# Ordering the shared transposed-activation buffer between the scalar engine and GpSimd in a fused ViT, window-attention and MoE-LSTM kernel

A Trainium2 kernel in raw Bass, reviewed for correctness before it was run.

## The reference

~~~python
import numpy as np
import jax
import jax.numpy as jnp
def _softmax(x, axis=-1):
    return jax.nn.softmax(x, axis=axis)
def _gelu(x):
    return jax.nn.gelu(x, approximate=True)
def _silu(x):
    return jax.nn.silu(x)
def _sigmoid(x):
    return jax.nn.sigmoid(x)
def _layernorm(x, axis=-1, eps=1e-05):
    m = jnp.mean(x, axis=axis, keepdims=True)
    v = jnp.var(x, axis=axis, keepdims=True)
    return (x - m) / jnp.sqrt(v + eps)
def _scatter_add(tgt, idx, src, axis=0):
    return tgt.at[idx].add(src)
def _segment_sum(src, seg, n):
    return jax.ops.segment_sum(src, seg, n)
kernel_name = 'mk_vit_tower_d1_tok_img512_r4_8607b3'
def setup_inputs(seed: int=0):
    np.random.seed(seed)
    _w = jnp.asarray
    def _rec_inputs():
        import jax
        import jax.numpy as jnp
        _rk = jax.random.key(seed)
        x = -0.000356955 + 1 * jax.random.normal(jax.random.fold_in(_rk, 1), (128, 3, 64, 64), jnp.float32)
        return x
    x = _rec_inputs()
    def _L0_tok_setup():
        import jax, jax.numpy as jnp
        import numpy as np
        key = jax.random.key(seed)
        k1, k2, k3 = jax.random.split(key, 3)
        B, C, H, W = (128, 3, 224, 224)
        E, p = (128, 16)
        K = C * p * p
        img = jax.random.normal(k1, (B, C, H, W), dtype=jnp.float32)
        w = jax.random.normal(k2, (E, K), dtype=jnp.float32) * (1.0 / np.sqrt(K))
        b = jax.random.normal(k3, (E,), dtype=jnp.float32)
        return {'img': img, 'w': w, 'b': b, 'patch_size': p}
    _L0_tok_all = _L0_tok_setup()
    _L0_tok_in = {k: v for k, v in _L0_tok_all.items() if k in ('w', 'b')}
    del _L0_tok_all
    def _L0_attn_setup():
        import jax, jax.numpy as jnp
        import numpy as np
        NUM_HEADS = 8
        WINDOW_SIZES = (9, 17)
        key = jax.random.key(seed)
        k1, k2, k3 = jax.random.split(key, 3)
        B, N, C = (2, 512, 128)
        x = jax.random.normal(k1, (B, N, C), dtype=jnp.float32)
        qkv_w = jax.random.normal(k2, (3 * C, C), dtype=jnp.float32) * C ** (-0.5)
        proj_w = jax.random.normal(k3, (C, C), dtype=jnp.float32) * C ** (-0.5)
        proj_b = jnp.zeros((C,), dtype=jnp.float32)
        return {'x': x, 'qkv_w': qkv_w, 'proj_w': proj_w, 'proj_b': proj_b}
    _L0_attn_all = _L0_attn_setup()
    _L0_attn_in = {k: v for k, v in _L0_attn_all.items() if k in ('qkv_w', 'proj_w', 'proj_b')}
    del _L0_attn_all
    def _L0_ffn_setup():
        import jax, jax.numpy as jnp
        import numpy as np
        S, B, I, O, H, E, K = (128, 32, 128, 128, 128, 8, 2)
        def _expert(x_seq, Wi, Wh, b, Wo, bo):
            Bsz = x_seq.shape[1]
            Hd = Wh.shape[0]
            def step(carry, xt):
                h, c = carry
                gates = xt @ Wi + h @ Wh + b
                i_, f_, g_, o_ = jnp.split(gates, 4, axis=-1)
                c = jax.nn.sigmoid(f_) * c + jax.nn.sigmoid(i_) * jnp.tanh(g_)
                h = jax.nn.sigmoid(o_) * jnp.tanh(c)
                return ((h, c), h @ Wo + bo)
            init = (jnp.zeros((Bsz, Hd), x_seq.dtype), jnp.zeros((Bsz, Hd), x_seq.dtype))
            _, ys = jax.lax.scan(step, init, x_seq)
            return ys
        key = jax.random.key(seed)
        ks = jax.random.split(key, 6)
        s = 0.02
        return {'x': jax.random.normal(ks[0], (S, B, I), dtype=jnp.float32), 'router_w': jax.random.normal(ks[1], (I, E), dtype=jnp.float32) * s, 'router_b': jnp.zeros((E,), dtype=jnp.float32), 'Wi': jax.random.normal(ks[2], (E, I, 4 * H), dtype=jnp.float32) * s, 'Wh': jax.random.normal(ks[3], (E, H, 4 * H), dtype=jnp.float32) * s, 'b': jnp.zeros((E, 4 * H), dtype=jnp.float32), 'Wo': jax.random.normal(ks[4], (E, H, O), dtype=jnp.float32) * s, 'bo': jnp.zeros((E, O), dtype=jnp.float32)}
    _L0_ffn_all = _L0_ffn_setup()
    _L0_ffn_in = {k: v for k, v in _L0_ffn_all.items() if k in ('router_w', 'router_b', 'Wi', 'Wh', 'b', 'Wo', 'bo')}
    del _L0_ffn_all
    return {'x': x, 'L0_tok_w': _L0_tok_in['w'], 'L0_tok_b': _L0_tok_in['b'], 'L0_attn_qkv_w': _L0_attn_in['qkv_w'], 'L0_attn_proj_w': _L0_attn_in['proj_w'], 'L0_attn_proj_b': _L0_attn_in['proj_b'], 'L0_ffn_router_w': _L0_ffn_in['router_w'], 'L0_ffn_router_b': _L0_ffn_in['router_b'], 'L0_ffn_Wi': _L0_ffn_in['Wi'], 'L0_ffn_Wh': _L0_ffn_in['Wh'], 'L0_ffn_b': _L0_ffn_in['b'], 'L0_ffn_Wo': _L0_ffn_in['Wo'], 'L0_ffn_bo': _L0_ffn_in['bo']}
def reference(x, L0_tok_w, L0_tok_b, L0_attn_qkv_w, L0_attn_proj_w, L0_attn_proj_b, L0_ffn_router_w, L0_ffn_router_b, L0_ffn_Wi, L0_ffn_Wh, L0_ffn_b, L0_ffn_Wo, L0_ffn_bo):
    import jax
    import jax.numpy as jnp
    def _L0_tok_ref(img, w, b, patch_size):
        import jax, jax.numpy as jnp
        import numpy as np
        B, C, H, W = img.shape
        p = patch_size
        Hp, Wp = (H // p, W // p)
        S = Hp * Wp
        patches = img.reshape(B, C, Hp, p, Wp, p)
        patches = patches.transpose(0, 2, 4, 1, 3, 5).reshape(B, S, C * p * p)
        out = jnp.einsum('bsk,ek->bse', patches, w) + b
        return out
    def _L0_attn_ref(x, qkv_w, proj_w, proj_b):
        import jax, jax.numpy as jnp
        import numpy as np
        NUM_HEADS = 8
        WINDOW_SIZES = (9, 17)
        B, N, C = x.shape
        H = NUM_HEADS
        D = C // H
        qkv = (x @ qkv_w.T).reshape(B, N, 3, H, D)
        q = qkv[:, :, 0].transpose(0, 2, 1, 3)
        k = qkv[:, :, 1].transpose(0, 2, 1, 3)
        v = qkv[:, :, 2].transpose(0, 2, 1, 3)
        scale = D ** (-0.5)
        scores = jnp.einsum('bhnd,bhmd->bhnm', q, k) * scale
        idx = jnp.arange(N)
        dist = jnp.abs(idx[:, None] - idx[None, :])
        max_neg = -jnp.finfo(scores.dtype).max
        out = jnp.zeros_like(q)
        for ws in WINDOW_SIZES:
            mask = dist <= ws // 2
            masked = jnp.where(mask[None, None], scores, max_neg)
            attn = jax.nn.softmax(masked, axis=-1)
            out = out + jnp.einsum('bhnm,bhmd->bhnd', attn, v)
        out = out / len(WINDOW_SIZES)
        out = out.transpose(0, 2, 1, 3).reshape(B, N, C)
        return out @ proj_w.T + proj_b
    def _L0_ffn_ref(x, router_w, router_b, Wi, Wh, b, Wo, bo):
        import jax, jax.numpy as jnp
        import numpy as np
        S, B, I, O, H, E, K = (128, 32, 128, 128, 128, 8, 2)
        def _expert(x_seq, Wi, Wh, b, Wo, bo):
            Bsz = x_seq.shape[1]
            Hd = Wh.shape[0]
            def step(carry, xt):
                h, c = carry
                gates = xt @ Wi + h @ Wh + b
                i_, f_, g_, o_ = jnp.split(gates, 4, axis=-1)
                c = jax.nn.sigmoid(f_) * c + jax.nn.sigmoid(i_) * jnp.tanh(g_)
                h = jax.nn.sigmoid(o_) * jnp.tanh(c)
                return ((h, c), h @ Wo + bo)
            init = (jnp.zeros((Bsz, Hd), x_seq.dtype), jnp.zeros((Bsz, Hd), x_seq.dtype))
            _, ys = jax.lax.scan(step, init, x_seq)
            return ys
        S_, B_, I_ = x.shape
        N = S_ * B_
        flat_x = x.reshape(N, I_)
        logits = flat_x @ router_w + router_b
        top_vals, top_idx = jax.lax.top_k(logits, K)
        rw = jax.nn.softmax(top_vals, axis=1)
        mask = (top_idx.T[:, None, :] == jnp.arange(E)[None, :, None]).astype(x.dtype)
        expert_x = (mask[..., None] * flat_x[None, None]).reshape(K, E, S_, B_, I_)
        run_e = jax.vmap(_expert, in_axes=(0, 0, 0, 0, 0, 0))
        run_ke = jax.vmap(run_e, in_axes=(0, None, None, None, None, None))
        out = run_ke(expert_x, Wi, Wh, b, Wo, bo)
        out = out.reshape(K, E, N, -1)
        y = jnp.einsum('ken,nk,keno->no', mask, rw, out)
        return y.reshape(S_, B_, -1)
    h = _L0_tok_ref(x, L0_tok_w, L0_tok_b, 16)
    h = h + _L0_attn_ref(_layernorm(h, axis=-1), L0_attn_qkv_w, L0_attn_proj_w, L0_attn_proj_b)
    h = h + _L0_ffn_ref(_layernorm(h, axis=-1), L0_ffn_router_w, L0_ffn_router_b, L0_ffn_Wi, L0_ffn_Wh, L0_ffn_b, L0_ffn_Wo, L0_ffn_bo)
    return h
_drawn_inputs = setup_inputs
def setup_inputs(seed=0):
    import zlib
    import numpy as np
    out = dict(_drawn_inputs(seed))
    spreads = {'L0_attn_proj_b': (0.0, 0.1),
     'L0_ffn_router_b': (0.0, 0.293),
     'L0_ffn_b': (0.0, 0.8),
     'L0_ffn_bo': (0.0, 0.1)}
    factors = {'L0_ffn_Wi': 8.0, 'L0_ffn_Wh': 8.0, 'L0_ffn_Wo': 6.974}
    for name, (base, spread) in spreads.items():
        noise = np.random.default_rng([zlib.crc32(name.encode()), seed]).standard_normal(out[name].shape)
        drawn = base * np.exp(spread * noise) if base else spread * noise
        out[name] = jnp.asarray(drawn.astype(out[name].dtype))
    for name, factor in factors.items():
        out[name] = (out[name] * factor).astype(out[name].dtype)
    return out
~~~

## The kernel before

This version failed with a data race:

~~~text
RaceCondition: Single-core race (core 0)
WRITE(xnT) without proper synchronization with prior op READ(xnT) which is Pool instruction #7, but this WRITE is only synchronized with Pool instructions through #4.
Prior Instruction I-1368 :  PL TensorCopy out=[dt.float32@xT_set:R[Pool_tmp_1373][[2048, 128], [1, 512]]] in=[dt.float32@xnT_set:[[512, 128], [1, 512]]]  update:S[xT_kept]++1
Current Instruction I-700 : ACT Activation wait:S[xn_tr]>=R[Activation_tmp_695] out=[dt.float32@xnT_set:[[512, 128], [1, 512]]] in=[dt.float32@bank2_set:[[512, 128], [1, 512]], 0, 1, 0] func=ActivationFunctionType.Copy  update:S[xnT_ready]++1
~~~

~~~python
from contextlib import ExitStack
import concourse.bass as bass
from concourse import mybir
ALU = mybir.AluOpType
ACT = mybir.ActivationFunctionType
AX_X = mybir.AxisListType.X
F32 = mybir.dt.float32
I32 = mybir.dt.int32
P = 128
IMAGES = 128
PATCHES = 16
TOKENS = IMAGES * PATCHES
KCH = 6
HEADS, DH = 8, 16
EXPERTS, TOPK = 8, 2
GATES = 4 * P
ROW_TILES = 4
SUPER = ROW_TILES * P
NSUPER = TOKENS // SUPER
LN_EPS = 1e-5
RSQRT_GUESS = float(0x5F3759DF)
NEWTON = 3
BIG = 3.0e38
SEQ = EXPERTS * TOPK * PATCHES
HALF = SEQ // 2
UNROLL = 4
BODIES = IMAGES // UNROLL
C_IDENT = 0
C_BAND = 128
C_OWN = 160
C_RANK = 166
C_COLS = 174
def vit_moe_lstm_kernel(nc, patches, tok_w, tok_b, qkv_w, proj_w, proj_b, router_w, router_b,
                        w_in, w_hid, gate_b, w_out, out_b, consts, out):
    with ExitStack() as ctx:
        def sb(name, shape, dt=F32):
            return ctx.enter_context(nc.sbuf_tensor(name, shape, dt))
        def sem(name):
            return ctx.enter_context(nc.semaphore(name))
        banks = [ctx.enter_context(nc.psum_tensor(f"bank{i}", [P, 512], F32)) for i in range(4)]
        quad = ctx.enter_context(nc.psum_tensor("quad", [P, 4, 512], F32))
        lowq = None
        cst = sb("cst", [P, C_COLS])
        ident = cst[:, C_IDENT:C_IDENT + P]
        tokw = sb("tokw", [P, KCH, P])
        tokb = sb("tokb", [P, 1])
        qkvw = sb("qkvw", [P, 3, P])
        projw = sb("projw", [P, P])
        projb = sb("projb", [P, P])
        rw_sb = sb("rw_sb", [P, EXPERTS])
        rb_sb = sb("rb_sb", [P, EXPERTS])
        wi = sb("wi", [P, EXPERTS, GATES])
        wh = sb("wh", [P, EXPERTS, GATES])
        wo = sb("wo", [P, EXPERTS, P])
        bo2 = sb("bo2", [2 * EXPERTS, P])
        h2 = sb("h2", [P, NSUPER * ROW_TILES, P])
        xT = sb("xT", [P, TOKENS])
        ckT = sb("ckT", [2 * SEQ // PATCHES, TOKENS])
        mix = sb("mix", [P, EXPERTS, TOKENS])
        w0 = mix[:, 0, :]
        w0b = mix[:, 1, :]
        pt = sb("pt", [P, KCH, SUPER])
        hT = sb("hT", [P, SUPER])
        h1 = sb("h1", [P, ROW_TILES, P])
        xc = sb("xc", [P, ROW_TILES, P])
        sq = sb("sq", [P, ROW_TILES, P])
        xn = sb("xn", [P, ROW_TILES, P])
        xnT = sb("xnT", [P, SUPER])
        qT = sb("qT", [P, SUPER])
        kx = sb("kx", [P, 2, SUPER])
        vt = sb("vt", [P, ROW_TILES, P])
        s_a = sb("s_a", [P, 512])
        s_b = sb("s_b", [P, 512])
        s_e = sb("s_e", [P, 512])
        s_p = sb("s_p", [P, 512])
        ax = sb("ax", [P, 32, 32])
        axT = sb("axT", [P, 32, 32])
        oT = sb("oT", [P, SUPER])
        st = sb("st", [P, 8, 32])
        sti = sb("sti", [P, ROW_TILES], I32)
        lg = sb("lg", [P, 6, ROW_TILES, EXPERTS])
        ck = sb("ck", [P, ROW_TILES, P])
        xm = sb("xm", [P, 2, SEQ])
        hs = sb("hs", [P, 2, SEQ])
        gt = sb("gt", [P, 2, 6 * P])
        prod = sb("prod", [P, 2, 2 * P])
        thc = sb("thc", [P, 2, P])
        hc = sb("hc", [P, SEQ])
        mst = sb("mst", [P, 2, 2 * SEQ])
        cst_s = sb("cst_s", [P, 2, 2 * SEQ])
        yT = pt[:, 0, :]
        scr_c = nc.dram_tensor("scr_c", [IMAGES, 16, PATCHES], F32).ap()
        scr_m = nc.dram_tensor("scr_m", [IMAGES, 16, PATCHES], F32).ap()
        names = """const_in w_small_in w_big_in w0_in bias_in w_ready patches_in embedded hT_ready h1_tr xn_ready
            xn_tr xnT_ready qkv_ready q_copied v_copied kx_ready scores_ready even_ready odd_ready exp_ready shifted axT_ready
            heads_ready oT_ready proj_ready xn2_ready xn2_tr xn2T_ready xT_kept router_ready gap_ready gexp_ready
            ck_ready ck_tr ckT_ready scr_stored dve_done pool_done act_done shift_ready
            xm_ready hc_done zeroed ones_ready tiles_open
            yT_psum yT_ready y_tr y_ready y_out""".split()
        S = {n: sem(n) for n in names}
        pair = {n: [sem(f"{n}{g}") for g in range(2)] for n in
                "gates_ready t_ready c_ready tr_ready thc_ready h_ready m_in c_in prod_ready".split()}
        block = ctx.enter_context(nc.Block())
        patches_v = patches.rearrange("(c p) n -> p c n", p=P)
        out_v = out.rearrange("(t p) c -> p t c", p=P)
        @block.sync
        def _(sp):
            sp.dma_start(cst[:, :], consts).then_inc(S["const_in"], 16)
            sp.dma_start(tokw[:, :, :], tok_w.rearrange("(c p) n -> p c n", p=P)).then_inc(S["w_small_in"], 16)
            sp.dma_start(tokb[:, :], tok_b).then_inc(S["w_small_in"], 16)
            sp.dma_start(pt[:, :, :], patches_v[:, :, 0:SUPER]).then_inc(S["patches_in"], 16)
            sp.dma_start(qkvw[:, :, :], qkv_w.rearrange("p (t n) -> p t n", t=3)).then_inc(S["w_small_in"], 16)
            sp.dma_start(projw[:, :], proj_w).then_inc(S["w_small_in"], 16)
            sp.dma_start(projb[:, :], proj_b.partition_broadcast(P)).then_inc(S["w_small_in"], 16)
            sp.dma_start(rw_sb[:, :], router_w).then_inc(S["w_small_in"], 16)
            sp.dma_start(rb_sb[:, :], router_b.partition_broadcast(P)).then_inc(S["w_small_in"], 16)
            sp.dma_start(wi[:, :, :], w_in.rearrange("e p n -> p e n")).then_inc(S["w_big_in"], 16)
            sp.dma_start(wh[:, :, :], w_hid.rearrange("e p n -> p e n")).then_inc(S["w_big_in"], 16)
            for half, dst in enumerate((w0, w0b)):
                sp.dma_start(dst.rearrange("p (e n) -> p e n", n=GATES),
                             w_in[4 * half:4 * half + 4, 0, :].partition_broadcast(P)).then_inc(S["w_big_in"], 16)
            sp.dma_start(wo[:, :, :], w_out.rearrange("e p n -> p e n")).then_inc(S["w_big_in"], 16)
            sp.dma_start(bo2[:, :], out_b).then_inc(S["w_big_in"], 16)
            sp.wait_ge(S["shift_ready"], 1)
            sp.dma_start(wi[0:1, :, :], gate_b.rearrange("e n -> (e n)").partition_broadcast(1)
                         .rearrange("o (e n) -> o e n", e=EXPERTS)).then_inc(S["bias_in"], 16)
            def store_routing(i):
                for r, scr in ((0, scr_c), (16, scr_m)):
                    sp.dma_start(scr[bass.ds(i * 32, 32), :, :].rearrange("s k b -> k s b"),
                                 ckT[r:r + 16, bass.ds(i * SUPER, SUPER)].rearrange("k (s b) -> k s b", b=PATCHES)
                                 ).then_inc(S["scr_stored"], 16)
            with sp.Fori(0, NSUPER - 1) as i:
                sp.wait_ge(S["embedded"], i + 1)
                sp.dma_start(pt[:, :, :], patches_v[:, :, bass.ds((i + 1) * SUPER, SUPER)]
                             ).then_inc(S["patches_in"], 16)
                sp.wait_ge(S["ckT_ready"], i + 1)
                store_routing(i)
            sp.wait_ge(S["ckT_ready"], NSUPER)
            store_routing(NSUPER - 1)
            sp.wait_ge(S["scr_stored"], 32 * NSUPER)
            def load_masks(j, half):
                src = scr_m[bass.ds(j * UNROLL + 2 * half, 2), :, :].rearrange("s k b -> (s k b)")
                sp.dma_start(mst[1:P, half, :], src.partition_broadcast(P - 1)).then_inc(pair["m_in"][half], 16)
            def load_weights(j, half):
                src = scr_c[bass.ds(j * UNROLL + 2 * half, 2), :, :].rearrange("s k b -> (s k b)")
                sp.dma_start(cst_s[:, half, :], src.partition_broadcast(P)).then_inc(pair["c_in"][half], 16)
            for half in range(2):
                load_masks(0, half)
                load_weights(0, half)
            with sp.Fori(0, BODIES - 1) as j:
                sp.wait_ge(S["xm_ready"], j * UNROLL + 2)
                load_masks(j + 1, 0)
                sp.wait_ge(S["xm_ready"], j * UNROLL + 4)
                load_masks(j + 1, 1)
                sp.wait_ge(S["hc_done"], j * UNROLL + 2 + 2)
                load_weights(j + 1, 0)
                sp.wait_ge(S["hc_done"], j * UNROLL + 4 + 2)
                load_weights(j + 1, 1)
            with sp.Fori(0, NSUPER) as w:
                sp.wait_ge(S["y_ready"], w + 1)
                rows = bass.ds(w * ROW_TILES, ROW_TILES)
                sp.dma_start(out_v[:, rows, :], h2[:, rows, :]).then_inc(S["y_out"], 16)
            sp.wait_ge(S["y_out"], 16 * NSUPER)
        @block.tensor
        def _(pe):
            pe.wait_ge(S["const_in"], 16)
            pe.wait_ge(S["w_small_in"], 16 * 7)
            with pe.Fori(0, NSUPER) as i:
                pe.wait_ge(S["patches_in"], (i + 1) * 16)
                for c in range(KCH):
                    m = pe.matmul(banks[0][:, :], tokw[:, c, :], pt[:, c, :], start=c == 0, stop=c == KCH - 1)
                m.then_inc(S["embedded"], 1)
                pe.wait_ge(S["hT_ready"], i + 1)
                for t in range(ROW_TILES):
                    m = pe.transpose(banks[1][:, t * P:(t + 1) * P], hT[:, t * P:(t + 1) * P], ident)
                m.then_inc(S["h1_tr"], 1)
                pe.wait_ge(S["xn_ready"], i + 1)
                for t in range(ROW_TILES):
                    m = pe.transpose(banks[2][:, t * P:(t + 1) * P], xn[:, t, :], ident)
                m.then_inc(S["xn_tr"], 1)
                pe.wait_ge(S["xnT_ready"], i + 1)
                pe.matmul(banks[0][:, :], qkvw[:, 0, :], xnT[:, :], start=True, stop=True)
                pe.matmul(banks[1][:, :], qkvw[:, 1, :], xnT[:, :], start=True, stop=True)
                for t in range(ROW_TILES):
                    m = pe.matmul(banks[2][:, t * P:(t + 1) * P], xnT[:, t * P:(t + 1) * P], qkvw[:, 2, :],
                                  start=True, stop=True)
                m.then_inc(S["qkv_ready"], 1)
                pe.wait_ge(S["q_copied"], i + 1)
                pe.wait_ge(S["kx_ready"], i + 1)
                pe.sem_inc(S["tiles_open"])
                for t in range(ROW_TILES):
                    for c in range(4):
                        for j in range(4):
                            tok = slice(t * P + 32 * j, t * P + 32 * j + 32)
                            m = pe.matmul(quad[32 * j:32 * j + 32, c, t * 64:(t + 1) * 64],
                                          qT[32 * c:32 * c + 32, tok], kx[32 * c:32 * c + 32, :, tok],
                                          start=True, stop=True)
                m.then_inc(S["scores_ready"], 1)
                pe.wait_ge(S["axT_ready"], i + 1)
                pe.wait_ge(S["v_copied"], i + 1)
                pe.sem_inc(S["tiles_open"])
                for t in range(ROW_TILES):
                    for j in range(4):
                        for c in range(4):
                            b0 = c * 8 + t * 2
                            m = pe.matmul(banks[j][32 * c:32 * c + 32, t * 64:(t + 1) * 64],
                                          vt[32 * j:32 * j + 32, t, 32 * c:32 * c + 32],
                                          axT[32 * j:32 * j + 32, b0:b0 + 2, :], start=True, stop=True)
                m.then_inc(S["heads_ready"], 1)
                pe.wait_ge(S["oT_ready"], i + 1)
                for t in range(ROW_TILES):
                    m = pe.matmul(quad[:, 0, t * P:(t + 1) * P], oT[:, t * P:(t + 1) * P], projw[:, :],
                                  start=True, stop=True)
                m.then_inc(S["proj_ready"], 1)
                pe.wait_ge(S["xn2_ready"], i + 1)
                for t in range(ROW_TILES):
                    m = pe.transpose(quad[:, 1, t * P:(t + 1) * P], xn[:, t, :], ident)
                m.then_inc(S["xn2_tr"], 1)
                pe.wait_ge(S["xn2T_ready"], i + 1)
                for t in range(ROW_TILES):
                    m = pe.matmul(quad[:, 2, t * EXPERTS:(t + 1) * EXPERTS], xnT[:, t * P:(t + 1) * P], rw_sb[:, :],
                                  start=True, stop=True)
                m.then_inc(S["router_ready"], 1)
                pe.wait_ge(S["ck_ready"], i + 1)
                for t in range(ROW_TILES):
                    m = pe.transpose(quad[:, 3, t * P:(t + 1) * P], ck[:, t, :], ident)
                m.then_inc(S["ck_tr"], 1)
            def gates(g, par):
                return banks[2 * g + par]
            def from_inputs(g, s, par):
                pe.wait_ge(S["xm_ready"], s + 1)
                for q in range(4):
                    e = 4 * g + q
                    pe.matmul(gates(g, par)[32 * q:32 * q + 32, :], xm[:, par, 32 * e:32 * e + 32], wi[:, e, :],
                              start=True, stop=False)
            def from_hidden(g, s, par):
                pe.wait_ge(pair["h_ready"][g], s + 1)
                for q in range(4):
                    e = 4 * g + q
                    m = pe.matmul(gates(g, par)[32 * q:32 * q + 32, :], hs[:, 1 - par, 32 * e:32 * e + 32],
                                  wh[:, e, :], start=False, stop=True)
                m.then_inc(pair["gates_ready"][g], 1)
            def turn(g, s):
                pe.wait_ge(pair["t_ready"][g], s + 1)
                pe.transpose(quad[:, g, 0:P], gt[:, g, 3 * P:4 * P], ident)
                pe.wait_ge(pair["c_ready"][g], s + 1)
                pe.transpose(quad[:, g, P:2 * P], gt[:, g, 4 * P:5 * P], ident).then_inc(pair["tr_ready"][g], 1)
            pe.wait_ge(S["w_ready"], 1)
            pe.wait_ge(S["ckT_ready"], NSUPER)
            from_inputs(0, 0, 0)
            from_inputs(1, 0, 0)
            from_hidden(0, 0, 0)
            def steps(base, last):
                for u in range(UNROLL):
                    s, par = base + u, u % 2
                    end = last and u == UNROLL - 1
                    if not end:
                        from_inputs(0, s + 1, 1 - par)
                    from_hidden(1, s, par)
                    turn(0, s)
                    if not end:
                        from_inputs(1, s + 1, 1 - par)
                        from_hidden(0, s + 1, 1 - par)
                    turn(1, s)
            with pe.Fori(0, BODIES - 1) as j:
                steps(j * UNROLL, False)
            steps((BODIES - 1) * UNROLL, True)
            pe.wait_ge(S["hc_done"], IMAGES + 2)
            pe.wait_ge(S["pool_done"], 1)
            with pe.Fori(0, NSUPER) as w:
                for e in range(EXPERTS):
                    pe.matmul(banks[0][:, :], wo[:, e, :], mix[:, e, bass.ds(w * SUPER, SUPER)],
                              start=e == 0, stop=False)
                pe.matmul(banks[0][:, :], bo2[:, :], ckT[0:2 * EXPERTS, bass.ds(w * SUPER, SUPER)],
                          start=False, stop=True).then_inc(S["yT_psum"], 1)
                pe.wait_ge(S["yT_ready"], w + 1)
                for t in range(ROW_TILES):
                    m = pe.transpose(banks[1][:, t * P:(t + 1) * P], pt[:, 0, t * P:(t + 1) * P], ident)
                m.then_inc(S["y_tr"], 1)
        @block.scalar
        def _(act):
            act.wait_ge(S["w_small_in"], 16 * 7)
            with act.Fori(0, NSUPER) as i:
                act.wait_ge(S["embedded"], i + 1)
                act.activation(hT[:, :], banks[0][:, :], ACT.Identity, bias=tokb[:, 0:1]).then_inc(S["hT_ready"], 1)
                act.wait_ge(S["xn_tr"], i + 1)
                act.activation(xnT[:, :], banks[2][:, :], ACT.Copy).then_inc(S["xnT_ready"], 1)
                act.wait_ge(S["qkv_ready"], i + 1)
                act.activation(qT[:, :], banks[0][:, :], ACT.Copy).then_inc(S["q_copied"], 1)
                act.activation(vt[:, :, :].rearrange("p t c -> p (t c)"), banks[2][:, :], ACT.Copy
                               ).then_inc(S["v_copied"], 1)
                act.wait_ge(S["even_ready"], i + 1)
                act.activation(s_e[:, :].rearrange("p (c r k) -> p c r k", c=4, k=PATCHES),
                               quad[:, :, 0:256].rearrange("p c (r i k) -> p c r i k", i=2, k=PATCHES)[:, :, :, 1, :],
                               ACT.Identity, scale=cst[:, C_OWN + 3:C_OWN + 4]).then_inc(S["odd_ready"], 1)
                for w in range(2):
                    act.wait_ge(S["shifted"], i * 2 + (w + 1))
                    act.activation(s_e[:, :], s_b[:, :], ACT.Exp).then_inc(S["exp_ready"], 1)
                act.wait_ge(S["xn2_tr"], i + 1)
                act.activation(xnT[:, :], quad[:, 1, :], ACT.Copy).then_inc(S["xn2T_ready"], 1)
                act.wait_ge(S["gap_ready"], i + 1)
                act.activation(st[:, 7, 0:4], st[:, 6, 0:4], ACT.Exp).then_inc(S["gexp_ready"], 1)
                act.wait_ge(S["ck_tr"], i + 1)
                act.activation(ckT[:, bass.ds(i * SUPER, SUPER)], quad[0:32, 3, :], ACT.Copy
                               ).then_inc(S["ckT_ready"], 1)
            def gate_tanh(g, s, par):
                act.wait_ge(pair["gates_ready"][g], s + 1)
                act.activation(gt[:, g, 0:GATES], banks[2 * g + par][:, :], ACT.Tanh).then_inc(pair["t_ready"][g], 1)
            def cell_tanh(g, s):
                act.wait_ge(pair["tr_ready"][g], s + 1)
                act.activation(thc[:, g, :], quad[:, g, P:2 * P], ACT.Tanh, scale=0.5
                               ).then_inc(pair["thc_ready"][g], 1)
            gate_tanh(0, 0, 0)
            def steps(base, last):
                for u in range(UNROLL):
                    s, par = base + u, u % 2
                    cell_tanh(0, s)
                    gate_tanh(1, s, par)
                    cell_tanh(1, s)
                    if not (last and u == UNROLL - 1):
                        gate_tanh(0, s + 1, 1 - par)
            with act.Fori(0, BODIES - 1) as j:
                steps(j * UNROLL, False)
            steps((BODIES - 1) * UNROLL, True)
            with act.Fori(0, NSUPER) as w:
                act.wait_ge(S["yT_psum"], w + 1)
                act.activation(yT, banks[0][:, :], ACT.Copy).then_inc(S["yT_ready"], 1)
        @block.vector
        def _(dve):
            done = S["dve_done"]
            def chain(base):
                count = [0]
                def own(ins):
                    count[0] += 1
                    ins.then_inc(done, 1)
                    dve.wait_ge(done, base + count[0])
                return own, count
            own, count = chain(0)
            own(dve.memset(ck[:, :, :], 0.0))
            dve.wait_ge(S["w_big_in"], 16 * 6)
            own(dve.tensor_tensor(wi[:, 0:4, :].rearrange("p e n -> p (e n)"),
                                  wi[:, 0:4, :].rearrange("p e n -> p (e n)"), w0, ALU.subtract))
            dve.tensor_tensor(wi[:, 4:8, :].rearrange("p e n -> p (e n)"),
                              wi[:, 4:8, :].rearrange("p e n -> p (e n)"), w0b, ALU.subtract
                              ).then_inc(S["shift_ready"], 1)
            own(dve.tensor_scalar(bo2[:, :], bo2[:, :], 2.0, None, ALU.mult))
            own(dve.tensor_scalar(wh[:, :, 0:2 * P], wh[:, :, 0:2 * P], 0.25, None, ALU.mult))
            own(dve.tensor_scalar(wh[:, :, 2 * P:3 * P], wh[:, :, 2 * P:3 * P], 0.5, None, ALU.mult))
            own(dve.tensor_scalar(wh[:, :, 3 * P:], wh[:, :, 3 * P:], 0.25, None, ALU.mult))
            dve.wait_ge(S["shift_ready"], 1)
            dve.wait_ge(S["bias_in"], 16)
            own(dve.tensor_scalar(wi[:, :, 0:2 * P], wi[:, :, 0:2 * P], 0.5, None, ALU.mult))
            own(dve.tensor_scalar(wi[:, :, 3 * P:], wi[:, :, 3 * P:], 0.5, None, ALU.mult))
            dve.memset(gt[:, :, 4 * P:], 0.0).then_inc(S["w_ready"], 1)
            dve.memset(hs[:, :, 0:HALF], 0.0).then_inc(pair["h_ready"][0], 1)
            dve.memset(hs[:, :, HALF:], 0.0).then_inc(pair["h_ready"][1], 1)
            dve.wait_ge(S["w_ready"], 1)
            setup = count[0]
            def rows(a):
                return a.unsqueeze(2).to_broadcast([P, ROW_TILES, P])
            def layernorm(own, src):
                own(dve.tensor_reduce(st[:, 0, 0:4], src, AX_X, ALU.add))
                own(dve.tensor_scalar(st[:, 1, 0:4], st[:, 0, 0:4], 1.0 / P, None, ALU.mult))
                own(dve.tensor_tensor(xc[:, :, :], src, rows(st[:, 1, 0:4]), ALU.subtract))
                own(dve.tensor_tensor(sq[:, :, :], xc[:, :, :], xc[:, :, :], ALU.mult))
                own(dve.tensor_reduce(st[:, 2, 0:4], sq[:, :, :], AX_X, ALU.add))
                own(dve.tensor_scalar(st[:, 3, 0:4], st[:, 2, 0:4], 1.0 / P, LN_EPS, ALU.mult, ALU.add))
                var, root, z, w = st[:, 3, 0:4], st[:, 4, 0:4], st[:, 5, 0:4], st[:, 5, 8:12]
                own(dve.tensor_scalar(sti[:, 0:4], st[:, 3, 0:4].bitcast(I32), 1, None, ALU.logical_shift_right))
                own(dve.tensor_scalar(root.bitcast(I32), sti[:, 0:4], -1.0, RSQRT_GUESS, ALU.mult, ALU.add))
                for _ in range(NEWTON):
                    own(dve.scalar_tensor_tensor(out=z, in0=root, scalar=-0.5, in1=root, op0=ALU.mult,
                                                 op1=ALU.mult))
                    own(dve.tensor_tensor(w, z, var, ALU.mult))
                    own(dve.scalar_tensor_tensor(out=root, in0=w, scalar=1.5, in1=root, op0=ALU.add, op1=ALU.mult))
                return dve.tensor_tensor(xn[:, :, :], xc[:, :, :], rows(st[:, 4, 0:4]), ALU.mult)
            def keys(a):
                return a.rearrange("p (r k) -> p r k", k=PATCHES)
            def own_col(n):
                return cst[:, C_OWN + n:C_OWN + n + 1]
            LINKS = 77
            dve.wait_ge(S["const_in"], 16)
            dve.wait_ge(S["w_small_in"], 16 * 7)
            with dve.Fori(0, NSUPER) as i:
                own, count = chain(i * LINKS + setup)
                dve.wait_ge(S["h1_tr"], i + 1)
                h1_p = banks[1][:, :].rearrange("p (t c) -> p t c", c=P)
                own(dve.tensor_tensor(h1[:, :, :], h1_p, projb[:, :].unsqueeze(1).to_broadcast([P, ROW_TILES, P]),
                                      ALU.add))
                layernorm(own, h1_p).then_inc(S["xn_ready"], 1)
                dve.wait_ge(S["qkv_ready"], i + 1)
                own(dve.tensor_scalar(kx[:, 0, :], banks[1][:, :], own_col(0), None, ALU.mult))
                dve.tensor_scalar(kx[:, 1, :], banks[1][:, :], own_col(1), None, ALU.mult).then_inc(S["kx_ready"], 1)
                dve.wait_ge(S["scores_ready"], i + 1)
                s_all = quad[:, :, 0:256].rearrange("p c (r i k) -> p c r i k", i=2, k=PATCHES)
                s_b4 = s_b[:, :].rearrange("p (c r k) -> p c r k", c=4, k=PATCHES)
                dve.tensor_scalar(s_b4, s_all[:, :, :, 0, :], own_col(2), None, ALU.mult).then_inc(S["even_ready"], 1)
                dve.wait_ge(S["even_ready"], i + 1)
                dve.wait_ge(S["odd_ready"], i + 1)
                own(dve.tensor_tensor(s_a[:, :], s_b[:, :], s_e[:, :], ALU.add))
                for w in range(2):
                    band = cst[:, C_BAND + w * PATCHES:C_BAND + (w + 1) * PATCHES] \
                        .unsqueeze(1).to_broadcast([P, 32, PATCHES])
                    own(dve.tensor_tensor(keys(s_b[:, :]), keys(s_a[:, :]), band, ALU.add))
                    own(dve.tensor_reduce(st[:, 0, :], keys(s_b[:, :]), AX_X, ALU.max))
                    dve.tensor_tensor(keys(s_b[:, :]), keys(s_b[:, :]),
                                      st[:, 0, :].unsqueeze(2).to_broadcast([P, 32, PATCHES]), ALU.subtract
                                      ).then_inc(S["shifted"], 1)
                    dve.wait_ge(S["exp_ready"], i * 2 + (w + 1))
                    own(dve.tensor_reduce(st[:, 1, :], keys(s_e[:, :]), AX_X, ALU.add))
                    own(dve.reciprocal(st[:, 2, :], st[:, 1, :]))
                    dst = s_p if w == 0 else s_e
                    own(dve.tensor_tensor(keys(dst[:, :]), keys(s_e[:, :]),
                                          st[:, 2, :].unsqueeze(2).to_broadcast([P, 32, PATCHES]), ALU.mult))
                own(dve.tensor_tensor(s_p[:, :], s_p[:, :], s_e[:, :], ALU.add))
                for h in range(2):
                    own(dve.tensor_scalar(ax[:, :, h * PATCHES:(h + 1) * PATCHES], keys(s_p[:, :]), own_col(2 + h),
                                          None, ALU.mult))
                dve.transpose(axT[:, :, :].rearrange("p a b -> p (a b)"), ax[:, :, :].rearrange("p a b -> p (a b)")
                              ).then_inc(S["axT_ready"], 1)
                dve.wait_ge(S["heads_ready"], i + 1)
                for j in range(4):
                    o_j = banks[j][:, 0:256].rearrange("p (t h q) -> p t h q", t=4, h=2)
                    d_j = oT[:, :].rearrange("p (t j q) -> p t j q", t=4, j=4)[:, :, j, :]
                    own(dve.tensor_scalar(d_j, o_j[:, :, 0, :], own_col(4), None, ALU.mult))
                    ins = dve.scalar_tensor_tensor(out=d_j, in0=o_j[:, :, 1, :], scalar=own_col(5), in1=d_j,
                                                   op0=ALU.mult, op1=ALU.add)
                    if j < 3:
                        own(ins)
                    else:
                        ins.then_inc(S["oT_ready"], 1)
                dve.wait_ge(S["proj_ready"], i + 1)
                proj = quad[:, 0, :].rearrange("p (t c) -> p t c", c=P)
                h2_i = h2[:, bass.ds(i * ROW_TILES, ROW_TILES), :]
                own(dve.tensor_tensor(h1[:, :, :], h1[:, :, :], proj, ALU.add))
                own(dve.tensor_copy(h2_i, h1[:, :, :]))
                layernorm(own, h1[:, :, :]).then_inc(S["xn2_ready"], 1)
                dve.wait_ge(S["router_ready"], i + 1)
                lgt, sc, oh1, oh2, l2, eq = (lg[:, n, :, :] for n in range(6))
                def cols(a):
                    return a.unsqueeze(2).to_broadcast([P, ROW_TILES, EXPERTS])
                rank = cst[:, C_RANK:C_RANK + EXPERTS].unsqueeze(1).to_broadcast([P, ROW_TILES, EXPERTS])
                own(dve.tensor_tensor(lgt, quad[:, 2, 0:32].rearrange("p (t e) -> p t e", e=EXPERTS),
                                      rb_sb[:, :].unsqueeze(1).to_broadcast([P, ROW_TILES, EXPERTS]), ALU.add))
                for n, (src, oh) in enumerate(((lgt, oh1), (l2, oh2))):
                    own(dve.tensor_reduce(st[:, n, 0:4], src, AX_X, ALU.max))
                    own(dve.tensor_tensor(eq, src, cols(st[:, n, 0:4]), ALU.is_equal))
                    own(dve.tensor_tensor(sc, eq, rank, ALU.mult))
                    own(dve.tensor_reduce(st[:, 2, 0:4], sc, AX_X, ALU.max))
                    own(dve.tensor_tensor(oh, sc, cols(st[:, 2, 0:4]), ALU.is_equal))
                    if n == 0:
                        own(dve.scalar_tensor_tensor(out=l2, in0=oh1, scalar=-BIG, in1=lgt, op0=ALU.mult,
                                                     op1=ALU.add))
                dve.tensor_tensor(st[:, 6, 0:4], st[:, 1, 0:4], st[:, 0, 0:4], ALU.subtract
                                  ).then_inc(S["gap_ready"], 1)
                dve.wait_ge(S["gexp_ready"], i + 1)
                own(dve.tensor_scalar(st[:, 3, 0:4], st[:, 7, 0:4], 1.0, None, ALU.add))
                own(dve.reciprocal(st[:, 4, 0:4], st[:, 3, 0:4]))
                own(dve.tensor_tensor(st[:, 5, 0:4], st[:, 7, 0:4], st[:, 4, 0:4], ALU.mult))
                for k, oh in enumerate((oh1, oh2)):
                    w_k = ck[:, :, 0:16].rearrange("p t (e k) -> p t e k", k=2)[:, :, :, k]
                    m_k = ck[:, :, 16:32].rearrange("p t (e k) -> p t e k", k=2)[:, :, :, k]
                    own(dve.scalar_tensor_tensor(out=w_k, in0=oh, scalar=0.5, in1=cols(st[:, 4 + k, 0:4]),
                                                 op0=ALU.mult, op1=ALU.mult))
                    copied = dve.tensor_copy(m_k, oh)
                    if k == 0:
                        own(copied)
                copied.then_inc(S["ck_ready"], 1)
            assert count[0] == LINKS, count[0]
            def cell_update(g, s):
                dve.wait_ge(pair["t_ready"][g], s + 1)
                dve.scalar_tensor_tensor(out=prod[:, g, :].rearrange("p (a u) -> p a u", u=P),
                                         in0=gt[:, g, 0:2 * P].rearrange("p (a u) -> p a u", u=P), scalar=1.0,
                                         in1=gt[:, g, 2 * P:].rearrange("p (a u) -> p a u", a=2)[:, :, 0:P],
                                         op0=ALU.add, op1=ALU.mult).then_inc(pair["prod_ready"][g], 1)
                dve.wait_ge(pair["prod_ready"][g], s + 1)
                dve.scalar_tensor_tensor(out=gt[:, g, 4 * P:5 * P], in0=prod[:, g, P:], scalar=0.5,
                                         in1=prod[:, g, 0:P], op0=ALU.mult, op1=ALU.add
                                         ).then_inc(pair["c_ready"][g], 1)
            def hidden(g, s, par):
                dve.wait_ge(pair["thc_ready"][g], s + 1)
                dve.wait_ge(S["hc_done"], s + 1)
                dve.scalar_tensor_tensor(out=hs[:, par, g * HALF:(g + 1) * HALF], in0=quad[:, g, 0:P], scalar=1.0,
                                         in1=thc[:, g, :], op0=ALU.add, op1=ALU.mult
                                         ).then_inc(pair["h_ready"][g], 1)
            cell_update(0, 0)
            def steps(base, last):
                for u in range(UNROLL):
                    s, par = base + u, u % 2
                    hidden(0, s, par)
                    cell_update(1, s)
                    hidden(1, s, par)
                    if not (last and u == UNROLL - 1):
                        cell_update(0, s + 1)
            with dve.Fori(0, BODIES - 1) as j:
                steps(j * UNROLL, False)
            steps((BODIES - 1) * UNROLL, True)
            with dve.Fori(0, NSUPER) as w:
                dve.wait_ge(S["y_tr"], w + 1)
                rows = h2[:, bass.ds(w * ROW_TILES, ROW_TILES), :]
                dve.tensor_tensor(rows, banks[1][:, :].rearrange("p (t c) -> p t c", c=P), rows, ALU.add
                                  ).then_inc(S["y_ready"], 1)
        @block.gpsimd
        def _(pool):
            pool.memset(mst[0:1, :, :], 1.0).then_inc(S["ones_ready"], 1)
            pool.memset(hc[:, :], 0.0).then_inc(S["hc_done"], 2)
            with pool.Fori(0, NSUPER) as i:
                pool.wait_ge(S["xn2T_ready"], i + 1)
                pool.tensor_copy(xT[:, bass.ds(i * SUPER, SUPER)], xnT[:, :]).then_inc(S["xT_kept"], 1)
            pool.wait_ge(S["xT_kept"], NSUPER)
            pool.memset(xT[0:1, :], 1.0).then_inc(S["ones_ready"], 1)
            pool.wait_ge(S["ones_ready"], 2)
            def masked_input(s, par, half, in_half, count):
                pool.wait_ge(pair["m_in"][half], count)
                x_s = xT[:, bass.ds(s * PATCHES, PATCHES)].unsqueeze(1).to_broadcast([P, 16, PATCHES])
                pool.tensor_tensor(xm[:, par, :].rearrange("p (k b) -> p k b", b=PATCHES), x_s,
                                   mst[:, half, in_half * SEQ:(in_half + 1) * SEQ]
                                   .rearrange("p (k b) -> p k b", b=PATCHES), ALU.mult).then_inc(S["xm_ready"], 1)
            def weighted_state(s, par, half, in_half, count):
                pool.wait_ge(pair["h_ready"][0], s + 2)
                pool.wait_ge(pair["h_ready"][1], s + 2)
                pool.wait_ge(pair["c_in"][half], count)
                pool.tensor_tensor(hc[:, :], hs[:, par, :], cst_s[:, half, in_half * SEQ:(in_half + 1) * SEQ],
                                   ALU.mult).then_inc(S["hc_done"], 1)
                pool.wait_ge(S["hc_done"], s + 1 + 2)
                by_choice = hc[:, :].rearrange("p (e k b) -> p e k b", k=2, b=PATCHES)
                pool.tensor_tensor(mix[:, :, bass.ds(s * PATCHES, PATCHES)], by_choice[:, :, 0, :],
                                   by_choice[:, :, 1, :], ALU.add).then_inc(S["act_done"], 1)
            masked_input(0, 0, 0, 0, 16)
            masked_input(1, 1, 0, 1, 16)
            def steps(j, last):
                for u in range(UNROLL):
                    s, par = j * UNROLL + u, u % 2
                    if u < 2 or not last:
                        masked_input(s + 2, par, (u // 2 + 1) % 2, par, j * 16 + (16 if u < 2 else 32))
                    weighted_state(s, par, u // 2, par, j * 16 + 16)
            with pool.Fori(0, BODIES - 1) as j:
                steps(j, False)
            steps(BODIES - 1, True)
            pool.wait_ge(S["act_done"], IMAGES)
            pool.memset(hc[:, :], 0.0).then_inc(S["pool_done"], 1)
def kernel(x, L0_tok_w, L0_tok_b, L0_attn_qkv_w, L0_attn_proj_w, L0_attn_proj_b, L0_ffn_router_w,
           L0_ffn_router_b, L0_ffn_Wi, L0_ffn_Wh, L0_ffn_b, L0_ffn_Wo, L0_ffn_bo):
    import numpy as _np
    import concourse.bacc as _bacc
    from concourse import mybir as _mybir
    from concourse.bass_utils import run_bass_kernel_spmd as _run
    consts = _np.zeros((P, C_COLS), _np.float32)
    consts[:, C_IDENT:C_IDENT + P] = _np.eye(P, dtype=_np.float32)
    q = _np.arange(P)[:, None] % PATCHES
    k = _np.arange(PATCHES)[None, :]
    for w, size in enumerate((9, 17)):
        consts[:, C_BAND + w * PATCHES:C_BAND + (w + 1) * PATCHES] = _np.where(abs(q - k) <= size // 2, 0.0, -BIG)
    odd = (_np.arange(P) // PATCHES) % 2
    for n, scale in enumerate((DH ** -0.5, 1.0, 0.5)):
        consts[:, C_OWN + 2 * n] = (1 - odd) * scale
        consts[:, C_OWN + 2 * n + 1] = odd * scale
    consts[:, C_RANK:C_RANK + EXPERTS] = EXPERTS - _np.arange(EXPERTS)
    a = _np.asarray
    side = 4
    patches = a(x).reshape(IMAGES, 3, side, 16, side, 16).transpose(1, 3, 5, 0, 2, 4).reshape(KCH * P, TOKENS)
    laid = [
        ("patches", patches),
        ("tok_w", a(L0_tok_w).T),
        ("tok_b", a(L0_tok_b).reshape(P, 1)),
        ("qkv_w", a(L0_attn_qkv_w).T),
        ("proj_w", a(L0_attn_proj_w).T),
        ("proj_b", a(L0_attn_proj_b)),
        ("router_w", a(L0_ffn_router_w)),
        ("router_b", a(L0_ffn_router_b)),
        ("w_in", a(L0_ffn_Wi)),
        ("w_hid", a(L0_ffn_Wh)),
        ("gate_b", a(L0_ffn_b)),
        ("w_out", a(L0_ffn_Wo)),
        ("out_b", a(L0_ffn_bo).repeat(TOPK, axis=0)),
        ("consts", consts),
    ]
    nc = _bacc.Bacc("TRN2", target_bir_lowering=False, num_devices=1)
    arrays, args = {}, []
    for name, arr in laid:
        arr = _np.ascontiguousarray(arr)
        arrays[f"in_{name}_dram"] = arr
        args.append(nc.dram_tensor(f"in_{name}_dram", arr.shape, _mybir.dt.from_np(arr.dtype),
                                   kind="ExternalInput").ap())
    args.append(nc.dram_tensor("out_dram", (TOKENS, P), _mybir.dt.float32, kind="ExternalOutput").ap())
    vit_moe_lstm_kernel(nc, *args)
    r = _run(nc, [arrays], core_ids=[0])
    return r.results[0]["out_dram"].reshape(IMAGES, PATCHES, P)
~~~

## The change

The tower runs as four 512-token tiles of patch embedding, windowed attention and routing, then 128 LSTM steps over eight experts, then an output projection. `xnT` holds the transposed layernorm twice per tile, and GpSimd saves the second copy into `xT`. The change makes ScalarE wait on `xT_kept` before it refills `xnT`. The opening memset of `mst` primes that semaphore with one increment, so tile 0 passes at once and each later tile waits for the previous tile's copy.

~~~diff
--- before.py
+++ after.py
@@ -283,8 +283,9 @@
             with act.Fori(0, NSUPER) as i:
                 act.wait_ge(S["embedded"], i + 1)
                 act.activation(hT[:, :], banks[0][:, :], ACT.Identity, bias=tokb[:, 0:1]).then_inc(S["hT_ready"], 1)
                 act.wait_ge(S["xn_tr"], i + 1)
+                act.wait_ge(S["xT_kept"], i + 1)
                 act.activation(xnT[:, :], banks[2][:, :], ACT.Copy).then_inc(S["xnT_ready"], 1)
                 act.wait_ge(S["qkv_ready"], i + 1)
                 act.activation(qT[:, :], banks[0][:, :], ACT.Copy).then_inc(S["q_copied"], 1)
                 act.activation(vt[:, :, :].rearrange("p t c -> p (t c)"), banks[2][:, :], ACT.Copy
@@ -501,16 +502,16 @@
                 dve.tensor_tensor(rows, banks[1][:, :].rearrange("p (t c) -> p t c", c=P), rows, ALU.add
                                   ).then_inc(S["y_ready"], 1)
         @block.gpsimd
         def _(pool):
-            pool.memset(mst[0:1, :, :], 1.0).then_inc(S["ones_ready"], 1)
+            pool.memset(mst[0:1, :, :], 1.0).then_inc(S["xT_kept"], 1)
             pool.memset(hc[:, :], 0.0).then_inc(S["hc_done"], 2)
             with pool.Fori(0, NSUPER) as i:
                 pool.wait_ge(S["xn2T_ready"], i + 1)
                 pool.tensor_copy(xT[:, bass.ds(i * SUPER, SUPER)], xnT[:, :]).then_inc(S["xT_kept"], 1)
-            pool.wait_ge(S["xT_kept"], NSUPER)
+            pool.wait_ge(S["xT_kept"], NSUPER + 1)
             pool.memset(xT[0:1, :], 1.0).then_inc(S["ones_ready"], 1)
-            pool.wait_ge(S["ones_ready"], 2)
+            pool.wait_ge(S["ones_ready"], 1)
             def masked_input(s, par, half, in_half, count):
                 pool.wait_ge(pair["m_in"][half], count)
                 x_s = xT[:, bass.ds(s * PATCHES, PATCHES)].unsqueeze(1).to_broadcast([P, 16, PATCHES])
                 pool.tensor_tensor(xm[:, par, :].rearrange("p (k b) -> p k b", b=PATCHES), x_s,
~~~

## The check

The check is the build for the chip, then a run in the instruction-level simulator with its race detector on. The run must end, and the outputs must be finite and agree with the reference within bounds. The ways it can end:

A. it passes
B. a data race: two accesses to the same memory (SBUF, PSUM or DRAM) that nothing orders, a PSUM bank conflict among them
C. a semaphore race: a wait that different increments can meet, or an increment or clear that is not ordered with a wait and can change what the wait sees
D. deadlock or hang: instructions wait on each other for ever, whether the build finds the cycle, the simulator stops, or the run times out
E. NaN or inf turns up in an output or on the way
F. wrong values: finite, but they differ from the reference by more than the check allows
G. a read of memory that was never written or still holds another tile's data, or an access out of bounds
H. the build refuses the kernel: no space, an operand or instruction that the hardware rules do not allow, or a check of the builder such as low-precision accumulation
I. the chip stops the program with an error

## The review, before the run

**The edited handshake.** `xT_kept` gets 1 from the `mst` memset and 1 per copy, 5 in all. ScalarE waits for `i + 1`: 1 on tile 0 (the memset), 2 on tile 1 (copy 0), up to 4 on tile 3. Copy `i` needs `xn2T_ready >= i + 1`, which ScalarE raises only after its own wait, so the count cannot run ahead and there is no cycle. GpSimd's `NSUPER + 1` = 5 covers the memset and all four copies. `ones_ready` now has one increment and a wait of 1. The reported race is closed.

**Tile loop, trips 1 to 3.**
- `banks[0..2]`: each overwrite follows `hT_ready`, `xn_ready`, `xnT_ready`, `q_copied`, `kx_ready`, `v_copied` or `oT_ready`. Safe.
- `quad` bank 3: ScalarE's `ckT` copy precedes its next `q_copied`, which TensorE awaits before scoring. Safe.
- `s_b`/`s_e`: ordered by `even_ready`, `odd_ready`, `shifted` and `exp_ready`, with two increments per trip for the last two. Safe.
- `pt`: refilled after `embedded`; only one DMA is in flight on `patches_in`. Safe.
- `scr_stored`: eight DMAs give 128, and only the total is awaited. Safe.
- The DVE chain advances 77 per trip, and the builder asserts it.

**LSTM algebra.** `hs` holds 2h and the cell column holds 2c. The 0.25/0.5 weight scalings and the 0.5 in `ck` agree with that. Replacing row 0 by the bias relies on layernorm rows summing to zero, which holds.

**LSTM buffers.**
- `hs`: `hc_done >= s + 1`, primed by 2, covers the read at step s-2. Safe.
- Gate banks: TensorE has waited for `t_ready` of the earlier use. Safe.
- `mst` and `cst_s` reloads: the `xm_ready` and `hc_done` counts match their last readers. Safe.
- `xm`: **least trusted.** `masked_input` waits only on `pair["m_in"][half]`. At step s GpSimd runs `masked_input(s + 2, par, ...)`, which overwrites the half that TensorE reads for step s.

For s >= 1 the overwrite is protected indirectly. The preceding `weighted_state(s-1)` waits for `h_ready[1] >= s + 1`. That needs `turn(1, s-1)`, which TensorE issues after `from_inputs(1, s)`.

For s = 0 there is no preceding `weighted_state`. GpSimd issues `masked_input(0, 0, 0, 0, 16)`, then `masked_input(1, 1, 0, 1, 16)`, then in body 0 `masked_input(2, 0, 1, 0, 16)`. The third writes `xm[:, 0, :]` after waiting only for `m_in[1] >= 16`. SP starts that load up front, behind `scr_stored`, with no knowledge of any step-0 matmul.

Meanwhile `from_inputs(0, 0, 0)` and `from_inputs(1, 0, 0)` read `xm[:, 0, :]` after `xm_ready >= 1`. No semaphore carries their completion back to GpSimd before the third write. The eight fp32 matmuls can easily outlast one masked multiply, so group 1 could even read step 2's inputs. A detector that follows synchronisation reports this whatever the timing, as it did for `xnT`.

**Output loop.** It has a second hole. TensorE transposes into `banks[1]` for tile w+1 after `yT_ready`, which comes from ScalarE. DVE's read of `banks[1]` for tile w signals only `y_ready`, and only SP waits on that. This PSUM overwrite has no ordering either, but it comes after the `xm` hazard.

**Smaller points.** The next `hc` write follows the `mix` read on GpSimd without a wait on `act_done`. Each Q7 core works on its own 16 partitions there, so this matters less. Memory layout and operand shapes are unchanged from a version that built and ran into tile 1. Every consumed buffer is initialised: `ck`, `hs`, the cell columns of `gt` and row 0 of `mst`.

The edit cures the reported place, but the run now reaches the LSTM prologue, where the double buffer lacks a first-step guard.

A 4%, B 90%, C 2%, D 1%, E 0.5%, F 1.5%, G 0.5%, H 0.4%, I 0.1%.
Forecast: B.

## The result

The version failed with a data race.

~~~text
RaceCondition: Single-core race (core 0)
WRITE(xm) without proper synchronization with prior op READ(xm) which is PE instruction #657, but this WRITE is only synchronized with PE instructions through #656.
Prior Instruction I-370 :  PE Matmult wait:S[xm_ready]>=1 out=[dt.float32@bank0_set:[[512, 32], [1, 512]]] in=[dt.float32@wi_set:[[4096, 128], [1, 512]], dt.float32@xm_set:[[512, 128], [1, 32]]] start_tensor_calc=True stop_tensor_calc=False tile_size=(128, 32) tile_position=(0, 0) 
Current Instruction I-1395 :  PL TensorTensor out=[dt.float32@xm_set:[[512, 128], [1, 256]]] in=[dt.float32@xT_set:R[Pool_tmp_1404][[2048, 128], [0, 16], [1, 16]], dt.float32@mst_set+512:[[1024, 128], [1, 256]]] op=AluOpType.mult  update:S[xm_ready]++1
~~~

## The repair

A later version passed the same check. Against the failing version:

~~~diff
--- before.py
+++ after.py
@@ -94,7 +94,7 @@
         names = """const_in w_small_in w_big_in w0_in bias_in w_ready patches_in embedded hT_ready h1_tr xn_ready
             xn_tr xnT_ready qkv_ready q_copied v_copied kx_ready scores_ready even_ready odd_ready exp_ready shifted axT_ready
             heads_ready oT_ready proj_ready xn2_ready xn2_tr xn2T_ready xT_kept router_ready gap_ready gexp_ready
-            ck_ready ck_tr ckT_ready scr_stored dve_done pool_done act_done shift_ready
+            ck_ready ck_tr ckT_ready scr_stored dve_done pool_done mixed shift_ready
             xm_ready hc_done zeroed ones_ready tiles_open
             yT_psum yT_ready y_tr y_ready y_out""".split()
         S = {n: sem(n) for n in names}
@@ -157,7 +157,7 @@
                 sp.wait_ge(S["hc_done"], j * UNROLL + 4 + 2)
                 load_weights(j + 1, 1)
             with sp.Fori(0, NSUPER) as w:
-                sp.wait_ge(S["y_ready"], w + 1)
+                sp.wait_ge(S["y_ready"], w + 2)
                 rows = bass.ds(w * ROW_TILES, ROW_TILES)
                 sp.dma_start(out_v[:, rows, :], h2[:, rows, :]).then_inc(S["y_out"], 16)
             sp.wait_ge(S["y_out"], 16 * NSUPER)
@@ -266,7 +266,7 @@
                 steps(j * UNROLL, False)
             steps((BODIES - 1) * UNROLL, True)
             pe.wait_ge(S["hc_done"], IMAGES + 2)
-            pe.wait_ge(S["pool_done"], 1)
+            pe.wait_ge(S["y_ready"], 1)
             with pe.Fori(0, NSUPER) as w:
                 for e in range(EXPERTS):
                     pe.matmul(banks[0][:, :], wo[:, e, :], mix[:, e, bass.ds(w * SUPER, SUPER)],
@@ -274,6 +274,7 @@
                 pe.matmul(banks[0][:, :], bo2[:, :], ckT[0:2 * EXPERTS, bass.ds(w * SUPER, SUPER)],
                           start=False, stop=True).then_inc(S["yT_psum"], 1)
                 pe.wait_ge(S["yT_ready"], w + 1)
+                pe.wait_ge(S["y_ready"], w + 1)
                 for t in range(ROW_TILES):
                     m = pe.transpose(banks[1][:, t * P:(t + 1) * P], pt[:, 0, t * P:(t + 1) * P], ident)
                 m.then_inc(S["y_tr"], 1)
@@ -504,7 +505,8 @@
         @block.gpsimd
         def _(pool):
             pool.memset(mst[0:1, :, :], 1.0).then_inc(S["xT_kept"], 1)
-            pool.memset(hc[:, :], 0.0).then_inc(S["hc_done"], 2)
+            pool.memset(hc[:, 0:P], 0.0).then_inc(S["hc_done"], 2)
+            pool.memset(hc[:, P:], 0.0).then_inc(S["mixed"], 1)
             with pool.Fori(0, NSUPER) as i:
                 pool.wait_ge(S["xn2T_ready"], i + 1)
                 pool.tensor_copy(xT[:, bass.ds(i * SUPER, SUPER)], xnT[:, :]).then_inc(S["xT_kept"], 1)
@@ -521,25 +523,27 @@
                 pool.wait_ge(pair["h_ready"][0], s + 2)
                 pool.wait_ge(pair["h_ready"][1], s + 2)
                 pool.wait_ge(pair["c_in"][half], count)
+                pool.wait_ge(S["mixed"], s + 1)
                 pool.tensor_tensor(hc[:, :], hs[:, par, :], cst_s[:, half, in_half * SEQ:(in_half + 1) * SEQ],
                                    ALU.mult).then_inc(S["hc_done"], 1)
                 pool.wait_ge(S["hc_done"], s + 1 + 2)
                 by_choice = hc[:, :].rearrange("p (e k b) -> p e k b", k=2, b=PATCHES)
                 pool.tensor_tensor(mix[:, :, bass.ds(s * PATCHES, PATCHES)], by_choice[:, :, 0, :],
-                                   by_choice[:, :, 1, :], ALU.add).then_inc(S["act_done"], 1)
+                                   by_choice[:, :, 1, :], ALU.add).then_inc(S["mixed"], 1)
             masked_input(0, 0, 0, 0, 16)
             masked_input(1, 1, 0, 1, 16)
             def steps(j, last):
                 for u in range(UNROLL):
                     s, par = j * UNROLL + u, u % 2
                     if u < 2 or not last:
+                        pool.wait_ge(pair["gates_ready"][1], s + 1)
                         masked_input(s + 2, par, (u // 2 + 1) % 2, par, j * 16 + (16 if u < 2 else 32))
                     weighted_state(s, par, u // 2, par, j * 16 + 16)
             with pool.Fori(0, BODIES - 1) as j:
                 steps(j, False)
             steps(BODIES - 1, True)
-            pool.wait_ge(S["act_done"], IMAGES)
-            pool.memset(hc[:, :], 0.0).then_inc(S["pool_done"], 1)
+            pool.wait_ge(S["mixed"], IMAGES + 1)
+            pool.memset(hc[:, :], 0.0).then_inc(S["y_ready"], 1)
 def kernel(x, L0_tok_w, L0_tok_b, L0_attn_qkv_w, L0_attn_proj_w, L0_attn_proj_b, L0_ffn_router_w,
            L0_ffn_router_b, L0_ffn_Wi, L0_ffn_Wh, L0_ffn_b, L0_ffn_Wo, L0_ffn_bo):
     import numpy as _np
~~~

## Which parts matter

Each of these was run through the same check:

- only the part of the repair at lines 160 to 269 (from `sp.wait_ge(S["y_ready"], w + 1)`) of the failing version: failed with a data race, as before
- only the part of the repair at lines 277 to 277 (from `for t in range(ROW_TILES):`) of the failing version: failed with a data race, as before
- the repair without its part at lines 160 to 269 (from `sp.wait_ge(S["y_ready"], w + 1)`) of the failing version: deadlocked ("DeadlockException: Deadlock detected! / simulate(): machine quiescent with 6 timeline(s) still parked — deadlock: /   core 0 I-1544: parked on SemWait { wait: SyncWait { sync_type: semaphore, id: 96, ant_name: Some("barrier_Pool_Activation_PE_DVE_SP_gather"), wait_mode: sem_ge_imm, wait_value: Some(4), wait_reg: None }, receive_overhead_ns: 8 }")
- the repair without its part at lines 277 to 277 (from `for t in range(ROW_TILES):`) of the failing version: failed with a data race ("PsumBankConflict: PSUM bank conflict (core 0): PE WRITE(bank1) and the earlier DVE READ(bank1) both use PSUM bank 1, partitions 0-31, and nothing orders them: the earlier instruction is DVE instruction #1129 and engine PE is only synchronized with DVE instructions through #1128. Two engines may not access one 2048-byte PSUM bank within the same 32-partition quadrant at the same time, reads included and whether or not their bytes overlap (here partitions 0-127 on DVE and 0-127 on PE): the bank is one single-ported RAM per partition and the hardware does n")
- the repair without its part at lines 507 to 524 (from `pool.memset(hc[:, :], 0.0).then_inc(S["hc_done"], 2)`) of the failing version: failed with a data race ("RaceCondition: Single-core race (core 0) / WRITE(hc) without proper synchronization with prior op READ(hc) which is Pool instruction #17, but this WRITE is only synchronized with Pool instructions through #16. / Prior Instruction I-1417 :  PL TensorTensor out=[dt.float32@mix_set:R[Pool_tmp_1422][[16384, 128], [2048, 8], [1, 16]]] in=[dt.float32@hc_set:[[256, 128], [32, 8], [1, 16]], dt.float32@hc_set+16:[[256, 128], [32, 8], [1, 16]]] op=AluOpType.add  update:S[mixed]++1")

## Why

**The fault.** `xm` is a two-slot buffer. TensorE reads slot 0 for step 0 in `from_inputs(0, 0, 0)` and `from_inputs(1, 0, 0)`, and GpSimd refills the same slot for step 2. Nothing makes the first refill wait for those reads. The change did not cause this: the same lines stood in the version before, whose run stopped earlier, at `xnT`.

GpSimd's program after the tile loop runs in this order:
- `masked_input(0, 0, 0, 0, 16)` fills slot 0 and raises `xm_ready` to 1.
- `masked_input(1, 1, 0, 1, 16)` fills slot 1.
- Body trip 0 with u = 0 issues `masked_input(2, 0, 1, 0, 16)`, which fills slot 0 again.

The only wait in the third call is `pool.wait_ge(pair["m_in"][half], count)`, that is `m_in[1] >= 16`. SP issues that load before the LSTM loop, after `scr_stored`. It therefore carries TensorE's progress only up to the tile loop's last transposes.

**The message fits this call.** The reader waits for the constant `S[xm_ready]>=1`, reads `xm` at offset 0 and has `tile_position=(0, 0)`. That is the q = 0 matmul of `from_inputs(0, 0, 0)`. The writer reads `mst_set+512`, which is half 1, first part, as u = 0 gives.

The code issues 164 matmuls and transposes per tile trip, 656 in four trips. This agrees with "only synchronized with PE instructions through #656".

**Why later refills are covered.** Before the refill at step s >= 1, `weighted_state(s-1)` waits for `h_ready[1] >= s + 1`. That comes from `hidden(1, s-1)`, which depends on `turn(1, s-1)`. TensorE issues that turn after `from_inputs(1, s)`. Step 0 has no preceding `weighted_state`.

**What removes it.** The line is `pool.wait_ge(pair["gates_ready"][1], s + 1)`, placed before `masked_input(s + 2, ...)`. `from_hidden(1, s, par)` raises that semaphore, and TensorE issues it after both `from_inputs` calls of step s. For s = 0 the wait is 1.

There is no cycle. Ahead of `from_hidden(1, 0, 0)` TensorE waits in this phase for `w_ready`, `ckT_ready`, `xm_ready >= 2`, which the two prologue calls give, and the primed `h_ready`; none of these needs the refill. This is a true ordering, not a way round the detector.

**What the runs decide.** The parts at 160 to 269 and at 277 each failed as before when applied alone, so neither touches the `xm` race. Three runs kept the `gates_ready` line and left out another part; none reported `xm`:
- Without 507 to 524, a race on `hc` appeared. The next `hc` multiply overwrites what the `mix` add still reads. The `mixed` semaphore, primed by the split memset, orders the two.
- Without 277, a PSUM conflict on `bank1` appeared between TensorE's write and the earlier DVE read. `pe.wait_ge(S["y_ready"], w + 1)` orders them.
- Without 160 to 269, the run deadlocked. TensorE's wait for `pool_done` stands before the output loop, while GpSimd's last memset now raises `y_ready`; no line raises `pool_done`. That part is the partner of the renamed increment. SP's `w + 2` allows for the extra increment.

So the repair cures three separate orderings, and the first one is the fault reported here.

**Not settled.** No run applied the `gates_ready` line alone or left out only that line. By the code it would clear this message and leave the `hc` and `bank1` faults (not run). The change to `xT_kept` is kept in the passing version.

## On a chip

It could do harm: the engines are independent, and the Trainium skill's "Trainium Architecture — The Big Picture" calls unsynchronised access to the same memory a real hazard. If GpSimd overtakes TensorE, step-0 matmuls would take step-2 inputs and give wrong numbers. Whether the timing on a chip would let it overtake is not shown.

## The review in hindsight

The review named the cause and the letter. The deciding step was to test the indirect protection trip by trip and see that it begins only at s = 1: "For s = 0 there is no preceding `weighted_state`." It identified the third `masked_input` call and the `from_inputs` reads that the tool then printed. It also named the unordered `banks[1]` read in the output loop, which the run without line 277 confirmed.

One weighting was wrong. The missing wait between the `mix` read and the next `hc` write was filed under smaller points because "Each Q7 core works on its own 16 partitions there". That speaks of the hardware, while the check asks for a semaphore. The run without 507 to 524 failed on exactly this pair. The code showed it: `act_done` was raised by every `mix` add but awaited only once, after the loop.

The remark that the eight matmuls "can easily outlast one masked multiply" had no timing behind it. The matmuls of each group go to different column groups, which can run concurrently. The forecast did not need it.

## What to carry to other kernels

When the refill of a double buffer is protected only through a chain of other semaphores, trace the first refill by itself: a link supplied by the previous trip may be missing in the prologue. When one reported race is cured, walk the rest of the program for the same shape, a reader whose completion does not reach the next writer; here three more stood behind the first. The race check also reported a GpSimd write that follows a GpSimd read of the same buffer with no semaphore between them, so an increment that is awaited only after the loop does not order its trips.
